# A change to a kernel

A Trainium2 kernel in Tile. Each change is traced through the code before it is run; then its result is given, and at the end why.

## The kernel

This version passes the check below. Parts that the changes do not touch are left out, as marked.

~~~python
import numpy as np
import concourse.bacc as bacc
import concourse.bass as bass
import concourse.tile as tile
from concourse import mybir
from concourse._compat import with_exitstack
from concourse.bass_utils import run_bass_kernel_spmd
F32 = mybir.dt.float32
I32 = mybir.dt.int32
AF = mybir.ActivationFunctionType
ALU = mybir.AluOpType
AX = mybir.AxisListType
PSUM = bass.MemoryType.PSUM
DRAM = bass.MemoryType.DRAM
P = 128
D = 256
KC = D // P
TC = 512
S = TC // P
# ... lines 20 to 198 left out
class Common:
# ... lines 200 to 208 left out
        return self.c[:, col : col + P]
    def stats(self, pool, xt):
        nc = self.nc
        st = pool.tile([P, S, 6], F32, name="bn_st")
        mv = pool.tile([P, S, 2], F32, name="bn_mv")
        for s in range(S):
            nc.vector.bn_stats(st[:, s, :], xt[:, s, :])
            nc.vector.bn_aggr(mv[:, s, :], st[:, s, :])
        return mv
    def rsqrt(self, pool, v, which, name):
        r = pool.tile([P, S], F32, name=name)
        self.nc.scalar.activation(r, v, AF.Sqrt, bias=self.eps[:, which : which + 1])
        self.nc.vector.reciprocal(r, r)
        return r
    def normalize(self, out, xt, mv, rstd):
        for s in range(S):
            self.nc.vector.tensor_scalar(
                out[:, s, :], xt[:, s, :], mv[:, s, 0:1], rstd[:, s : s + 1],
                ALU.subtract, ALU.mult,
            )
    def to_features(self, psum, tok, put):
        for kc in range(KC):
            pt = psum.tile([P, TC], F32, tag="mm", name="pt")
            for s in range(S):
                self.nc.tensor.transpose(
                    pt[:, s * P : (s + 1) * P], tok[:, s, kc * P : (kc + 1) * P], self.ident
                )
            put(kc, pt)
class Plan:
    def __init__(self):
        self.steps = {}
    def at(self, step, fn, *args):
        self.steps.setdefault(step, []).append((fn, args))
    def run(self, tc):
        with tc.manual_schedule():
            for step in sorted(self.steps):
                for fn, args in self.steps[step]:
                    fn(*args)
def laying(plan, order, n, stage):
    places = sum(len(p) for p in order.values())
    seen = {}
    def lay(fn, *args):
        name = f"{stage}.{fn.__name__.strip('<>')}"
        i = seen[name] = seen.get(name, -1) + 1
        plan.at(n * places + order[name][i], fn, *args)
    return lay
class Banks:
    def __init__(self, ctx, tc, name, n):
        self.free = [
            ctx.enter_context(tc.tile_pool(name=f"{name}{i}", bufs=1, space=PSUM))
            for i in range(n)
        ]
        self.held = {}
    def take(self, shape, name):
        pool = self.free.pop(0)
        t = pool.tile(shape, F32, tag="bank", name=name)
        self.held[id(t)] = (t, pool)
        return t
    def give(self, t):
        self.free.append(self.held.pop(id(t))[1])
@with_exitstack
def rwkv_phase(ctx, tc, cm, nb, nt, x_in, x_out, w, beside):
    nc = tc.nc
    wp = ctx.enter_context(tc.tile_pool(name="a_w", bufs=1))
    p1 = ctx.enter_context(tc.tile_pool(name="a_1", bufs=1))
    p2 = ctx.enter_context(tc.tile_pool(name="a_2", bufs=2))
    p3 = ctx.enter_context(tc.tile_pool(name="a_3", bufs=3))
    p4 = ctx.enter_context(tc.tile_pool(name="a_4", bufs=4))
    sm = ctx.enter_context(tc.tile_pool(name="a_s", bufs=4))
    psum = ctx.enter_context(tc.tile_pool(name="a_ps", bufs=4, space=PSUM))
    pone = ctx.enter_context(tc.tile_pool(name="a_p1", bufs=1, space=PSUM))
    pd = ctx.enter_context(tc.tile_pool(name="a_pd", bufs=2, space=PSUM))
    dram = ctx.enter_context(tc.tile_pool(name="a_dr", bufs=3, space=DRAM))
    NJ = HD // NC
    vec = wp.tile([P, V_END], F32, name="a_vec")
    nc.scalar.dma_start(vec, w["vec"])
    sq = {}
    for n in ("Wr", "Wk", "Wv", "Wg", "Wo"):
        sq[n] = wp.tile([P, KC, D], F32, name=f"a_{n}")
        nc.scalar.dma_start(sq[n], w[n].rearrange("(c p) n -> p c n", p=P))
# ... lines 289 to 294 stand in the diff
    nc.scalar.dma_start(sel, w["consts"][:, C_SEL:C_RED].rearrange("p (j m) -> p j m", j=NJ))
    w1 = wp.tile([P, KC, NFF], F32, name="a_w1")
    nc.scalar.dma_start(w1, w["w1"].rearrange("(c p) n -> p c n", p=P))
    w2 = wp.tile([P, NFF // P, D], F32, name="a_w2")
    nc.scalar.dma_start(w2, w["w2"].rearrange("(c p) n -> p c n", p=P))
    few = wp.tile([P, 4], F32, name="a_few")
    for i, v in enumerate((EPS_LN, -0.5, -1.0, EPS_RMS)):
        nc.vector.memset(few[:, i : i + 1], v)
    last = wp.tile([P, nb, KC], F32, name="a_last")
    nc.vector.memset(last, 0.0)
    state = wp.tile([P, nb, KC, NJ, NC], F32, name="a_state")
    nc.vector.memset(state, 0.0)
    def col(v, kc):
        return vec[:, v + kc : v + kc + 1]
    def rows(ap):
        return ap.rearrange("(s p) d -> p s d", p=P)
    def each(i):
        return few[:, i : i + 1].to_broadcast([P, S])
    def small(out, a, b, op):
        nc.gpsimd.tensor_tensor(out, a, b, op)
    def transposes(x, kc):
        pt = psum.tile([P, TC], F32, tag="mm", name="pt")
        for s in range(S):
            nc.tensor.transpose(
                pt[:, s * P : (s + 1) * P], x[:, s, kc * P : (kc + 1) * P], cm.ident
            )
        return pt
    plan = Plan()
    def front(n, c):
        b, t = n % nb, n // nb
        def load():
            c["x"] = p1.tile([P, S, D], F32, name="a_x")
            nc.sync.dma_start(c["x"], rows(x_in(b, t)))
            c["st"] = sm.tile([P, S, 6], F32, name="bn_st")
            c["mv"] = sm.tile([P, S, 2], F32, name="bn_mv")
        def stats(s):
            nc.vector.bn_stats(c["st"][:, s, :], c["x"][:, s, :])
            nc.vector.bn_aggr(c["mv"][:, s, :], c["st"][:, s, :])
        def scales():
            mean, var = c["mv"][:, :, 0], c["mv"][:, :, 1]
            rs, r2, sh, s2 = (
                sm.tile([P, S], F32, name=f"a_{n}") for n in ("rs", "r2", "sh", "s2")
            )
            small(rs, var, each(0), ALU.add)
            small(rs, rs, each(1), ALU.pow)
            small(r2, rs, rs, ALU.mult)
            small(r2, r2, var, ALU.mult)
            small(r2, r2, each(3), ALU.add)
            small(r2, r2, each(1), ALU.pow)
            small(r2, r2, rs, ALU.mult)
            small(sh, mean, each(2), ALU.mult)
            small(s2, sh, r2, ALU.mult)
            small(sh, sh, rs, ALU.mult)
            c["rs"], c["sh"], c["r2"], c["s2"] = rs, sh, r2, s2
        def normal(s):
            if s == 0:
                c["hn"] = p1.tile([P, S, D], F32, tag="a_hn", name="a_hn")
            nc.scalar.activation(
                c["hn"][:, s, :], c["x"][:, s, :], AF.Identity,
                bias=c["s2"][:, s : s + 1], scale=c["r2"][:, s : s + 1],
            )
        def turn(kc):
            c["pt", kc] = transposes(c["hn"], kc)
        def turned(kc):
            if kc == 0:
                c["h"] = p1.tile([P, KC, TC + 1], F32, name="a_h")
                nc.scalar.copy(c["h"][:, :, 0], last[:, b, :])
            nc.scalar.activation(
                c["h"][:, kc, 1 : TC + 1], c["pt", kc], AF.Copy, scale=col(V_LN1, kc)
            )
            if kc == KC - 1:
                nc.scalar.copy(last[:, b, :], c["h"][:, :, TC])
        def differ():
            c["xx"] = p1.tile([P, KC, TC], F32, name="a_xx")
            nc.gpsimd.tensor_tensor(
                c["xx"], c["h"][:, :, 0:TC], c["h"][:, :, 1 : TC + 1], ALU.subtract
            )
        def scaled(i, pool, tag):
            c["m", i] = pool.tile([P, KC, TC], F32, tag=tag, name="a_mix")
            for kc in range(KC):
                nc.scalar.activation(
                    c["m", i][:, kc, :], c["xx"][:, kc, :], AF.Copy, scale=col(V_MU + KC * i, kc)
                )
        def mixed(i):
            nc.gpsimd.tensor_tensor(
                c["m", i], c["m", i], c["h"][:, :, 1 : TC + 1], ALU.add
            )
        def project(name, i, mc, pool=psum, tag="mm"):
            pp = pool.tile([P, TC], F32, tag=tag, name=f"p_{name}")
            for kc in range(KC):
                nc.tensor.matmul(
                    pp, sq[name][:, kc, mc * P : (mc + 1) * P], c["m", i][:, kc, :],
                    start=(kc == 0), stop=(kc == KC - 1),
                )
            c["p", name, mc] = pp
        def take(name, mc, func):
            if mc == 0:
                c[name] = p2.tile([P, KC, TC], F32, name=f"a_{name}")
            nc.scalar.activation(c[name][:, mc, :], c["p", f"W{name}", mc], func)
        def v_out(mc):
            if mc == 0:
                c["vd"] = dram.tile([D, TC], F32, name="a_vd")
            rows_of = c["vd"][mc * P : (mc + 1) * P, :].rearrange("(i q) t -> q i t", q=NC)
# ... lines 398 to 413 stand in the diff
                c["d", half], wb[:, half * P : (half + 1) * P], c["tw"], start=True, stop=True
            )
        def decayed(half, i):
            if i == 0:
                nc.scalar.activation(c["d", half], c["d", half], AF.Exp, bias=col(V_W0, half))
            else:
                nc.scalar.activation(c["d", half], c["d", half], AF.Exp, scale=-1.0)
        lay = laying(plan, RWKV_ORDER, n, "front")
        lay(load)
        for s in range(S):
            lay(stats, s)
        lay(scales)
        for s in range(S):
            lay(normal, s)
        for kc in range(KC):
            lay(turn, kc)
            lay(turned, kc)
        lay(differ)
        pools = {2: (p2, "a_m"), 1: (p2, "a_m"), 3: (p2, "a_m"), 0: (p2, "a_mr"), 4: (p1, "a_mg")}
        for k, i in enumerate((2, 1, 3, 0, 4)):
            lay(scaled, i, *pools[i])
            lay(mixed, i)
        for mc in range(KC):
            lay(project, "Wv", 2, mc)
            lay(take, "v", mc, AF.Copy)
            lay(v_out, mc)
            lay(project, "Wk", 1, mc)
            lay(take, "k", mc, AF.Copy)
            lay(project, "Wg", 4, mc)
            lay(take, "g", mc, AF.Silu)
        lay(lora_in)
        lay(lora_act)
        for half in range(KC):
            lay(decay, half)
            lay(decayed, half, 0)
            lay(decayed, half, 1)
            lay(project, "Wr", 0, half, pone, "a_r")
    def back(n, c):
        b, t = n % nb, n // nb
        def v_in(half, js):
            vb = p4.tile([P, NC, TC], F32, name="a_vb")
            src = c["vd"][half * P + js * NC, :]
            ap = bass.AP(
                c["vd"].tensor, src.offset, [[0, HD], [HD * TC, P // HD], [1, NC * TC]]
            )
            nc.sync.dma_start(vb.rearrange("p n t -> p (n t)"), ap)
            c["vb", half, js] = vb
        def enter(half, js):
            vb = c["vb", half, js]
            nc.gpsimd.tensor_tensor(
                vb, vb, c["k"][:, half : half + 1, :].to_broadcast([P, NC, TC]), ALU.mult
            )
        def begin(half, js):
            c["sc", half, js] = p3.tile([P, NC, TC + 1], F32, name="a_sc")
            nc.scalar.copy(c["sc", half, js][:, :, 0], state[:, b, half, js, :])
        def scan(half, js, j):
            sc = c["sc", half, js]
            nc.vector.tensor_tensor_scan(
                sc[:, j, 1 : TC + 1], c["d", half], c["vb", half, js][:, j, :], sc[:, j, 0:1],
                ALU.mult, ALU.add,
            )
        def read(half, js):
            sc = c["sc", half, js]
            r = c["p", "Wr", half]
            nc.vector.tensor_tensor(
                sc[:, :, 0:TC], sc[:, :, 0:TC],
                r.unsqueeze(1).to_broadcast([P, NC, TC]), ALU.mult,
            )
            nc.scalar.copy(state[:, b, half, js, :], sc[:, :, TC])
        def add(half, js):
            if js == 0:
                c["acc", half] = pone.tile([P, TC], F32, tag="a_acc", name="a_acc")
            for q in range(NC):
                nc.tensor.matmul(
                    c["acc", half][q * QB : (q + 1) * QB, :], sel[:, js, :],
                    c["sc", half, js][:, q, 0:TC],
                    start=(js == 0), stop=(js == NJ - 1),
                )
        def bonus(half):
            c["ruk", half] = p2.tile([P, TC], F32, name="a_ruk")
            nc.vector.scalar_tensor_tensor(
                c["ruk", half], c["p", "Wr", half], col(V_U, half), c["k"][:, half, :],
                ALU.mult, ALU.mult,
            )
        def bonus_sum(half):
            c["pb", half] = psum.tile([P, TC], F32, tag="mm", name="p_bonus")
# ... lines 500 to 506 left out
        def centre(half):
            c["pc", half] = psum.tile([P, TC], F32, tag="mm", name="p_cen")
# ... lines 509 to 513 left out
        def vary(half):
            c["pv", half] = psum.tile([P, TC], F32, tag="mm", name="p_var")
# ... lines 516 to 530 left out
        def reload():
            c["xb"] = p2.tile([P, S, D], F32, tag="a_xb", name="a_x")
            nc.sync.dma_start(c["xb"], rows(x_in(b, t)))
        def renormal(s):
            if s == 0:
                c["xn"] = p1.tile([P, S, D], F32, name="a_xn")
# ... lines 537 to 540 left out
        def out_of(h):
            if h == 0:
                c["x1"] = p1.tile([P, S, D], F32, name="a_x1")
            c["po", h] = psum.tile([P, 2, D], F32, tag="mm", name="a_po")
# ... lines 545 to 551 left out
        def joined(h):
            r = slice(2 * h, 2 * h + 2)
# ... lines 554 to 567 left out
        def normal(s):
            if s == 0:
                c["h2n"] = p1.tile([P, S, D], F32, tag="a_hn", name="a_h2n")
# ... lines 571 to 577 left out
        def turned(kc):
            if kc == 0:
                c["h2"] = p1.tile([P, KC, TC], F32, name="a_h2")
            nc.scalar.activation(c["h2"][:, kc, :], c["pt", kc], AF.Copy, scale=col(V_LN2, kc))
        def wide(fc):
            pf = psum.tile([P, TC], F32, tag="mm", name="p_f1")
# ... lines 584 to 589 left out
        def gelu(fc):
            if fc == 0:
                c["a"] = p1.tile([P, NFF // P, TC], F32, name="a_act")
            nc.scalar.activation(c["a"][:, fc, :], c["pf", fc], AF.Gelu)
        def narrow(s, k):
            if k == 0:
                c["pf2", s] = psum.tile([P, D], F32, tag="mm", name="a_pf")
# ... lines 597 to 607 left out
        for half in range(KC):
# ... lines 609 to 640 left out
        for kc in range(KC):
# ... lines 642 to 657 left out
def mixed_phase(ctx, tc, cm, nb, nt, x_in, x_out, edge, pos, wgt, xs, w):
# ... lines 659 to 668 left out
    p1 = ctx.enter_context(tc.tile_pool(name="c_1", bufs=1))
    wp = ctx.enter_context(tc.tile_pool(name="c_w", bufs=1))
# ... lines 671 to 689 left out
    wout = vp.tile([P, G, D], F32, name="c_wout")
    nc.scalar.dma_start(wout, w["W_out"].rearrange("(c p) n -> p c n", p=P))
    router = wp.tile([P, KC, 2 * E1], F32, name="c_router")
# ... lines 693 to 696 left out
    one = vp.tile([P, 1], F32, name="c_one")
    nc.vector.memset(one, 1.0)
    few = wp.tile([P, 1], F32, name="c_few")
    nc.vector.memset(few, -0.5)
    past = wp.tile([P, nb, G, NCONV - 1], F32, name="c_past")
    nc.vector.memset(past, 0.0)
    state = wp.tile([P, nb, G, NM, NC], F32, name="c_state")
    nc.vector.memset(state, 0.0)
    n_pages, full, shift = (wp.tile([P, 2 * E1], F32, name=f"c_{n}") for n in ("np", "full", "shift"))
    taken_pages = wp.tile([P, 2], F32, name="c_taken")
    before = wp.tile([P, S + 1, 2 * E1], F32, name="c_before")
# ... lines 708 to 710 left out
    apart = wp.tile([1, 1], F32, name="c_apart")
# ... lines 712 to 734 left out
    def by_quarters(name, pairs):
        out = banks.take([P, P], name)
        for i, (a, b) in enumerate(pairs):
            for s in range(S):
                nc.tensor.matmul(
                    out[s * QB : (s + 1) * QB, :], a, b[:, s * P : (s + 1) * P],
                    start=(i == 0), stop=(i == len(pairs) - 1), skip_group_check=True,
# ... lines 742 to 753 left out
    def norm_of(key, n, c, use, lay_use, pool=p1, tag="c_n"):
# ... lines 755 to 762 left out
        def normed(s):
            if s == 0:
                c[key, "n"] = pool.tile([P, S, D], F32, tag=tag, name=f"{key}_n")
# ... lines 766 to 773 left out
        for kc in range(KC):
            lay(turn, kc)
            lay_use(use, kc)
    def experts(n, c):
        b, t = n % nb, n // nb
        lay = laid(n, "experts")
        def load():
            c["x"] = p4.tile([P, S, D], F32, name="c_x")
# ... lines 782 to 791 left out
        def logit_out():
            c["lt"] = p1.tile([P, P], F32, name="b_lt")
# ... lines 794 to 839 left out
        def gate_out():
            gt = p1.tile([E0 * S, P], F32, tag="c_out", name="b_gt")
# ... lines 842 to 845 left out
        def weights(k, i):
            es = batches[k]
            t = p1.tile([P, 4, 2 * P], F32, name=f"b_w{i}")
# ... lines 849 to 851 left out
        def gates_in(k):
            es = [e for e in batches[k] if e >= SH0]
            c["gb", k] = p1.tile([P, 4, TC], F32, name="b_gb")
# ... lines 855 to 865 left out
        def gelu(k):
            c["act", k] = p1.tile([P, 4, TC], F32, name="b_act")
# ... lines 868 to 877 left out
        def down(k, s):
            h = s // 2
            if s % 2 == 0:
                c["pa", k, h] = banks.take([P, 2, D], "b_acc")
# ... lines 882 to 886 left out
        def added(k, h):
            r = slice(2 * h, 2 * h + 2)
# ... lines 889 to 916 left out
    def front(n, c):
        b, t = n % nb, n // nb
        lay = laid(n, "front")
        def turned(kc):
            if kc == 0:
                c["z"] = p1.tile([P, KC, TC], F32, name="c_z")
# ... lines 923 to 954 left out
        def b_out():
            bt = p1.tile([P, P], F32, tag="c_out", name="c_bt")
# ... lines 957 to 969 left out
        def soft(g, i):
            if i == 0:
                c["e", g] = p1.tile([P, TC], F32, name="c_e")
# ... lines 973 to 975 left out
            else:
                c["p1", g] = banks.take([P, TC], "p_1")
                nc.scalar.activation(c["p1", g], c["e", g], AF.Identity, bias=one[:, 0:1])
                c["ln", g] = p1.tile([P, TC], F32, name="c_ln")
                nc.scalar.activation(c["ln", g], c["p1", g], AF.Ln)
        def lost(g):
            nc.vector.scalar_tensor_tensor(
                c["e", g], c["p1", g], one[:, 0:1], c["e", g], ALU.subtract, ALU.subtract
            )
            banks.give(c["p1", g])
        def less(g):
            nc.gpsimd.tensor_tensor(c["e", g], c["ln", g], c["e", g], ALU.subtract)
        def dt(g):
            c["dt", g] = p1.tile([P, TC], F32, name="c_dt")
# ... lines 990 to 993 left out
        def dx(g):
            c["dx", g] = p1.tile([P, TC], F32, name="c_dx")
# ... lines 996 to 1021 left out
    def back(n, c):
# ... lines 1023 to 1045 left out
        def taken_res(g):
            if g == 0:
                c["res"] = p1.tile([P, G, TC], F32, name="c_res")
# ... lines 1049 to 1054 left out
        def enter(g, m, h):
            if h == 0:
                c["u", g, m] = p3.tile([P, NC, TC], F32, name="c_u")
            r = slice(2 * h, 2 * h + 2)
# ... lines 1059 to 1076 left out
        def add(g, m):
            if m == 0:
                c["acc", g] = banks.take([P, TC], "p_y")
            for q in range(NC):
                nc.tensor.matmul(
                    c["acc", g][q * QB : (q + 1) * QB, :], red, c["u", g, m][:, q, :],
                    start=(m == 0), stop=(m == NM - 1), skip_group_check=True,
# ... lines 1084 to 1090 left out
        def out_of(s):
            h = s // 2
            if s % 2 == 0:
                c["po", h] = banks.take([P, 2, D], "p_out")
# ... lines 1095 to 1099 left out
        def summed(h):
            r = slice(2 * h, 2 * h + 2)
# ... lines 1102 to 1157 left out
                c["both"] = l1.tile([P, S, 2 * E1], F32, name="c_both")
                nc.vector.tensor_tensor(c["both"], c["hot", 0], c["X"][:, 0, :, :], ALU.add)
# ... lines 1160 to 1177 left out
        def take_pages():
# ... lines 1179 to 1186 left out
            for g in range(2):
                e = slice(g * E1, (g + 1) * E1)
# ... lines 1189 to 1198 left out
        def note_pages():
# ... lines 1200 to 1203 left out
            half = slice(n % 2 * 2 * E1, (n % 2 + 1) * 2 * E1)
# ... lines 1205 to 1212 left out
            nc.vector.tensor_tensor(c["both"], far, tiles(ahead), ALU.mult)
            nc.vector.tensor_tensor(row, row, tiles(shift), ALU.add)
            nc.vector.tensor_tensor(row, row, c["both"], ALU.add)
# ... lines 1216 to 1298 left out
def grouped_phase(ctx, tc, cm, n, x_in, x_mid, x_out, edge, pos, wgt, xs, w):
    nc = tc.nc
    npg = blocks(n * S)
    p1 = ctx.enter_context(tc.tile_pool(name="d_1", bufs=1))
# ... lines 1303 to 1310 left out
    ys = [dram.tile([npg * P, D], F32, name=f"d_ys{g}") for g in range(2)]
    kept = {}
    def keep(g, i):
        t = wps[(3 * g + i) % 4].tile([P, E1 * D], F32, tag="kept", name=f"d_w{g}{i}")
        part = E1 * D // 4
        for k in range(4):
            cols = slice(k * part, (k + 1) * part)
# ... lines 1318 to 1321 left out
    owner = p1.tile([1, 2, npg], I32, name="d_owner")
    inside = []
    for j in range(n // 2):
        t = p1.tile([P, npg], F32, name=f"d_in{j}")
# ... lines 1326 to 1329 left out
    for g in range(2):
# ... lines 1331 to 1336 left out
        nc.vector.tensor_scalar_mul(owner[:, g, :], own, float(D))
# ... lines 1338 to 1340 left out
    at = plan.at
    def rows(ap):
        return ap.rearrange("(s p) d -> p s d", p=P)
    def work(g, q, c):
        r = slice(q * S * P, (q + 1) * S * P)
        def load():
            c["x"] = p3.tile([P, S, D], F32, name="d_xb")
# ... lines 1348 to 1362 left out
        def experts_of():
            _, c["e"] = nc.values_load_multi_w_load_instructions(
                owner[0:1, g, q * S : (q + 1) * S], engines=[mybir.EngineType.PE],
                min_val=0, max_val=(E1 - 1) * D, skip_runtime_bounds_check_because="a page has one of E1 experts",
            )
        def part(j, i):
            return kept[g, i][:, bass.ds(c["e"][j], D)]
        def wide(h):
            c["pw", h] = banks.take([P, 2, D], "d_pw")
# ... lines 1372 to 1383 left out
        def times(h):
            js = slice(2 * h, 2 * h + 2)
# ... lines 1386 to 1397 left out
        def narrow(h):
            c["po", h] = banks.take([P, 2, D], "d_po")
# ... lines 1400 to 1404 left out
        def out(h):
            if h == 0:
                c["y"] = p2.tile([P, S, D], F32, name="d_yb")
# ... lines 1408 to 1425 left out
        for kc in range(KC):
# ... lines 1427 to 1434 left out
    def combine(g, i, c):
        src, dst = ((x_in, x_mid), (x_mid, x_out))[g]
        def load():
            c["x"] = p3.tile([P, S, D], F32, name="d_x")
            nc.sync.dma_start(c["x"], rows(src(i)))
        def fetch(s):
            for k in range(K1):
                j = (i * S + s) * 2 + g
                c["y", s, k] = yp.tile([P, D], F32, name="d_y")
# ... lines 1444 to 1470 left out
def layers(tc, nb, nt, w, out):
# ... lines 1472 to 1475 left out
    with (
        tc.tile_pool(name="const", bufs=1) as pool,
        tc.tile_pool(name="between", bufs=1, space=DRAM) as dram,
    ):
# ... lines 1480 to 1483 left out
        def chunks(name):
            made = [dram.tile([TC, D], F32, name=f"{name}_{i}") for i in range(n)]
# ... lines 1486 to 1489 left out
        xs = [dram.tile([rows, D], F32, name=f"xs{g}_dr") for g in range(2)]
        def beside(b, t):
            part = rows // n
            i = (b * nt + t) * part
            for g in range(2):
                nc.sync.dma_start(
                    xs[g][i : i + part, :].rearrange("(j p) d -> p j d", p=P),
                    zero.unsqueeze(1).to_broadcast([P, part // P, D]),
# ... lines 1498 to 1500 left out
        with tc.tile_pool(name="zero", bufs=1) as zp:
            zero = zp.tile([P, D], F32, name="zero_sb")
# ... lines 1503 to 1519 left out
    same = (head[:, None] == head[None, :]).astype(np.float32)
# ... lines 1521 to 1538 left out
def host_layouts(inputs):
# ... lines 1540 to 1556 left out
    rows = np.arange(D).reshape(KC, P // HD, HD).transpose(0, 2, 1).reshape(-1)
    for n in ("Wr", "Wk", "wB"):
# ... lines 1559 to 1562 left out
    for n in ("Wr", "Wk", "wA", "wB"):
# ... lines 1564 to 1571 left out
    w["mvec"] = np.concatenate(
        [grouped(s["W_conv"])] + [columns(s[n]) for n in ("b_conv", "b_dt", "D")]
# ... lines 1574 to 1579 left out
    for g in range(2):
# ... lines 1581 to 1584 left out
        w[f"experts{g}"] = (
            w[f"experts{g}"].reshape(E1, P, KC + 1, D).transpose(2, 1, 0, 3).reshape(KC + 1, P, E1 * D)
# ... lines 1587 to 1604 left out
~~~

## The check

Each version is built for the chip and then run in the instruction-level simulator with its race detector on. The run must end, and the outputs must be finite and agree with the reference within bounds. A version can fail by a data race, a semaphore race, a deadlock, NaN or inf, wrong values, a read of memory that it has not written, or a refusal by the build. The simulator fills memory that was never written with NaN and refuses most reads of bytes that still belong to an earlier tile. Tile gives a tile its slot at its first write; tiles of one tag take their slots in the order in which the code first writes them, while other ready work may be reordered; a deadlock over slots is found when the kernel is built.

## Change 1, to the kernel above

~~~diff
--- before.py
+++ after.py
@@ -289,6 +289,8 @@
     lora = w["wA"].shape[1]
     wa = wp.tile([P, KC, lora], F32, name="a_wA")
     nc.scalar.dma_start(wa, w["wA"].rearrange("(c p) n -> p c n", p=P))
+    assert 2 * lora == P
+    TH = TC // 2
     wb = wp.tile([lora, D], F32, name="a_wB")
     nc.scalar.dma_start(wb, w["wB"])
     sel = wp.tile([P, NJ, QB], F32, name="a_sel")
@@ -398,16 +400,21 @@
             for q in range(NC):
                 nc.scalar.dma_start(rows_of[q], c["v"][q * QB : (q + 1) * QB, mc, :])
         def lora_in():
-            pl = psum.tile([P, TC], F32, tag="mm", name="p_lora")
+            pl = psum.tile([P, TH], F32, tag="mm", name="p_lora")
             for kc in range(KC):
-                nc.tensor.matmul(
-                    pl[:lora, :], wa[:, kc, :], c["m", 3][:, kc, :],
-                    start=(kc == 0), stop=(kc == KC - 1),
-                )
+                for i in range(2):
+                    nc.tensor.matmul(
+                        pl[i * lora : (i + 1) * lora, :], wa[:, kc, :],
+                        c["m", 3][:, kc, i * TH : (i + 1) * TH],
+                        start=(kc == 0), stop=(kc == KC - 1), skip_group_check=True,
+                    )
             c["pl"] = pl
         def lora_act():
             c["tw"] = p1.tile([lora, TC], F32, name="a_tw")
-            nc.scalar.activation(c["tw"], c["pl"][:lora, :], AF.Tanh)
+            for i in range(2):
+                nc.scalar.activation(
+                    c["tw"][:, i * TH : (i + 1) * TH], c["pl"][i * lora : (i + 1) * lora, :], AF.Tanh
+                )
         def decay(half):
             c["d", half] = pd.tile([P, TC], F32, name="a_d")
             nc.tensor.matmul(
~~~

### Trace

1. The diff, hunk by hunk.
- Hunk 1 adds `assert 2 * lora == P` and `TH = TC // 2` = 256. It touches no buffer.
- Hunk 2, `lora_in`: `pl` (pool `psum`, tag "mm", bufs 4) changes from [128, 512] to [128, 256]. One accumulation group on partitions 0..lora-1 becomes two groups, on `pl[0:lora]` and `pl[lora:2*lora]`, each over half of the columns of `c["m", 3]`. The order is kc outer, i inner, with `skip_group_check=True`.
- Hunk 2, `lora_act`: one Tanh becomes two. Each reads one partition half of `pl` and writes one column half of `c["tw"]` ([lora, 512], pool `p1`).

2. Does the assert hold? `lora = w["wA"].shape[1]` comes from the inputs, whose shapes are not printed. The later steps take lora = 64, the only value for which the assert passes with P = 128. The old code gives only lora ≤ 128 (`wb` is [lora, D]). This stays open as an unseen value.

3. Space and slots. `pl` now takes 256 × 4 = 1024 bytes per partition. The tag "mm" is sized to its largest tile, and `pt` and `p_{name}` are still [128, 512] fp32 = 2048 bytes, one bank. The slot size and the count of tiles taken from "mm" are unchanged. `lay(lora_in)` and `lay(lora_act)` are each still called once, so `order[name][i]` is indexed as before. The first write of `pl` and its last read stay in the same plan steps, so no new slot cycle forms.

4. The matmuls run by hand, KC = 2, lora = 64, TH = 256:
- kc=0, i=0: out `pl[0:64, 0:256]`, lhsT `wa[:, 0, :]` [128, 64], rhs `m3[:, 0, 0:256]`, start=True.
- kc=0, i=1: out `pl[64:128, 0:256]`, same lhsT, rhs `m3[:, 0, 256:512]`, start=True.
- kc=1, i=0: out `pl[0:64]`, lhsT `wa[:, 1, :]`, rhs `m3[:, 1, 0:256]`, start=False, stop=True.
- kc=1, i=1: out `pl[64:128]`, rhs `m3[:, 1, 256:512]`, start=False, stop=True.

Shapes agree: K = 128 partitions on both operands, M = 64 output partitions, N = 256 ≤ 512 columns inside one bank.

5. Does the second `start=True` clear the written-bits of the first group, so that kc=1, i=0 overwrites instead of adding? The Trainium skill, "PSUM — Partial Sum Buffer", states that a first matmul clears the bits of the whole bank only on the 32-partition quadrants it writes, and that groups in different quadrants of one bank are independent.
- The first matmul writes partitions 0..63: it clears quadrants 0 and 1, then sets columns 0..255 there.
- The second writes partitions 64..127: it clears quadrants 2 and 3 only. Bits in quadrants 0 and 1 stay set.
- The third finds bits set in quadrants 0 and 1 and adds. The fourth finds bits set in quadrants 2 and 3 and adds.

With lora = 64 both groups cover whole quadrants, so no partial quadrant is shared. The slices `pl[i * lora : (i + 1) * lora, :]` close the question.

6. Do two TensorE writes into one bank collide? The same page says that different column tiles may write one bank at once on disjoint partitions, while different row tiles may not. All four matmuls read `wa[:, kc, :]` and `c["m", 3][:, kc, ...]` from partition 0 over all 128 rows, so there is one row tile. The outputs start at partitions 0 and 64, which are two column tiles at allowed positions. The group check is switched off by `skip_group_check=True`, a keyword that `by_quarters` uses for the same interleaving: i outer, quarters inner, `start=(i == 0)`. The collision needs different row tiles, and these operands have none.

7. The activations run by hand:
- i=0: in `pl[0:64, 0:256]`, out `tw[0:64, 0:256]`.
- i=1: in `pl[64:128, 0:256]`, out `tw[0:64, 256:512]`.

Both have shape [64, 256] on each side. Every byte read was written in step 4: partitions 0..63 by the i=0 group and 64..127 by the i=1 group, columns 0..255. Every byte of `tw` is written before `decay` reads `c["tw"]` whole.

8. Are the values the same? Before: `tw[r, t] = tanh(sum_kc wa[:, kc, r] · m3[:, kc, t])` for t in 0..511. After, for t = 0 and t = 255: `pl[r, t]` holds tokens 0..255 and goes to `tw[r, t]`. For t = 256: `pl[64 + r, 0]` holds `m3[:, kc, 256]` and goes to `tw[r, 256]`. For t = 511: `pl[64 + r, 255]` goes to `tw[r, 511]`. The sum over kc runs in the same order 0, 1. The mapping is identical, token for token.

9. Is the i=1 activation legal, with input starting at partition 64 in PSUM and output at partition 0 in SBUF? ScalarE may read PSUM and write SBUF. The Trainium skill, "SBUF — State Buffer", states that an operand is one start address with steps, that its partitions come from dim 0, and that the instruction carries one count of active channels. Here each operand has its own start (64 and 0, both quadrant-aligned), dim 0 steps one row, and the count is 64 on both. There is one tensor input and no pointer scalar. Whether the builder accepts differing input and output start partitions on ScalarE, the Trainium skill does not say. The encoding has room for it; a small risk of refusal remains.

10. Ordering. All accesses go through tiles, with no hand-written semaphore added or removed. TensorE writes and ScalarE reads of `pl` lie in one tile, and Tile tracks them by bank. All four matmuls are traced in `lora_in` before either activation in `lora_act`, so both reads depend on finished writes, and no later matmul writes `pl`. The two activations are neighbours on ScalarE: they read disjoint partitions and write disjoint columns of `tw`, so neither reads what the other wrote. The matmuls in `decay` read both halves of `tw` and depend on both writes. The next chunk's `a_tw` (bufs 1) waits for release after those reads, as the tile's lifetime dictates. Tanh is used twice in a row, so no other table set comes between.

11. Weighing. No step found a fault that is certain. The riskiest new access is the second `start=True` matmul into the bank of `pl` while the first group is open; it is closed by `pl[i * lora : (i + 1) * lora, :]` with `2 * lora == P`, which puts the groups in quadrants 0–1 and 2–3. The remaining risks are both refusals at build: the assert on an unprinted `lora`, and the partition shift from 64 to 0 in the second activation. Neither is shown by the printed lines. The forecast is that the version passes.

Verdict before the run: it passes the check (chance of passing: 85 in 100).

### Result

The version passed the check. It also gave the right result on a Trainium2 chip.

## Why change 1 passed

A near version failed with a data race:

~~~text
PsumBankConflict: PSUM bank conflict (core 0): PE WRITE(a_d_348) and the earlier PE WRITE(a_d_348) both use PSUM bank 6, partitions 0-31, and nothing orders them: the earlier instruction is PE instruction #29 and engine PE is only synchronized with PE instructions through #28. PSUM collision: two Tensor Engine matmuls from different row tiles (stationary operands at SBUF partitions 0 and 64, tiling mode 64x128) write the same PSUM bank quadrant (partitions 0-127 and 0-127) without ordering. The PE array runs different row tiles of one tiling mode concurrently; on trn2 this is NRT error 1004 (PSUM_COLLISION) at 4 or more fp32 columns per matmul and silently wrong sums at 1-2 columns.
[cut]
~~~

From that version to this one:

~~~diff
--- before.py
+++ after.py
@@ -292,7 +292,6 @@
     assert 2 * lora == P
     TH = TC // 2
-    wb = wp.tile([P, D], F32, name="a_wB")
-    for i in range(2):
-        nc.scalar.dma_start(wb[i * lora : (i + 1) * lora, :], w["wB"])
+    wb = wp.tile([lora, D], F32, name="a_wB")
+    nc.scalar.dma_start(wb, w["wB"])
     sel = wp.tile([P, NJ, QB], F32, name="a_sel")
     nc.scalar.dma_start(sel, w["consts"][:, C_SEL:C_RED].rearrange("p (j m) -> p j m", j=NJ))
@@ -412,14 +411,14 @@
             c["pl"] = pl
         def lora_act():
-            c["tw"] = p1.tile([P, TH], F32, name="a_tw")
-            nc.scalar.activation(c["tw"], c["pl"], AF.Tanh)
+            c["tw"] = p1.tile([lora, TC], F32, name="a_tw")
+            for i in range(2):
+                nc.scalar.activation(
+                    c["tw"][:, i * TH : (i + 1) * TH], c["pl"][i * lora : (i + 1) * lora, :], AF.Tanh
+                )
         def decay(half):
             c["d", half] = pd.tile([P, TC], F32, name="a_d")
-            for i in range(2):
-                r = slice(i * lora, (i + 1) * lora)
-                nc.tensor.matmul(
-                    c["d", half][:, i * TH : (i + 1) * TH], wb[r, half * P : (half + 1) * P],
-                    c["tw"][r, :], start=True, stop=True,
-                )
+            nc.tensor.matmul(
+                c["d", half], wb[:, half * P : (half + 1) * P], c["tw"], start=True, stop=True
+            )
         def decayed(half, i):
             if i == 0:
~~~

The rule comes from the Trainium skill, "PSUM — Partial Sum Buffer": different column tiles may write one bank together on disjoint partitions, different row tiles may not, and a first matmul clears written-bits only on the quadrants it writes.

In `lora_in`, `pl[i * lora : (i + 1) * lora, :]` puts the two open groups on partitions 0–63 and 64–127, so neither `start=True` clears the other's bits. All four matmuls take `wa[:, kc, :]` from partition 0 over 128 rows: one row tile.

The other protection is `c["tw"][:, i * TH : (i + 1) * TH]` in `lora_act`. It brings both halves back to partitions 0–63, so each `decay` call is one matmul with `wb` starting at partition 0.

The near version kept `tw` as `[P, TH]`, loaded `wb` twice and multiplied `wb[r, ...]` by `c["tw"][r, :]`. The message names two PE writes to `a_d_348` in bank 6, with stationary operands at partitions 0 and 64. They are the two trips of that loop in `decay`. Their columns, 0–255 and 256–511, are disjoint, but `a_d` is 512 × 4 = 2048 bytes, one bank, and both write partitions 0–127. At 256 columns the message's rule gives error 1004 on a chip (not run).

The trace in hindsight. Steps 5 and 6 cleared the new matmuls in `lora_in`: two groups in quadrants 0–1 and 2–3, written from one row tile. The near version has the same `lora_in`, so its failure tests the layout of `tw` and the matmuls in `decay`, not those two steps. 

Step 2 rested on the unprinted `lora`; the pass settles it at 64 through `assert 2 * lora == P`. Step 3 rested partly on the left-out `RWKV_ORDER`. Step 9 left open whether the builder accepts an activation from partition 64 to partition 0; the build took it and the chip run gave the right result.

The trace treated that shift only as a risk of refusal. It did not note that the shift also keeps `decay` on one row tile.

To carry over. When 64-wide halves are packed onto PSUM partitions 0 and 64, check that interleaved accumulation groups own whole quadrants, then follow the packed data to the next matmul: stationary operands at partitions 0 and 64 are different row tiles and, in one tiling mode, must not write the same bank and quadrant unordered, even in disjoint columns.
